# Moving the gather of the front-key probabilities from GpSimd to ScalarE in the attention pipeline

A Trainium2 kernel in raw Bass, reviewed for correctness before it was run.

## The reference

~~~python
import numpy as np
import jax
import jax.numpy as jnp
def _softmax(x, axis=-1):
    return jax.nn.softmax(x, axis=axis)
def _gelu(x):
    return jax.nn.gelu(x, approximate=True)
def _silu(x):
    return jax.nn.silu(x)
def _sigmoid(x):
    return jax.nn.sigmoid(x)
def _layernorm(x, axis=-1, eps=1e-05):
    m = jnp.mean(x, axis=axis, keepdims=True)
    v = jnp.var(x, axis=axis, keepdims=True)
    return (x - m) / jnp.sqrt(v + eps)
def _scatter_add(tgt, idx, src, axis=0):
    return tgt.at[idx].add(src)
def _segment_sum(src, seg, n):
    return jax.ops.segment_sum(src, seg, n)
kernel_name = 'mk_seq_postln_d1_jaxref_r8_4600a5'
def setup_inputs(seed: int=0):
    np.random.seed(seed)
    _w = jnp.asarray
    def _L0_attn_setup():
        import jax, jax.numpy as jnp
        import numpy as np
        DIM = 256
        N_HEAD = 16
        N_KV_HEAD = 4
        DQK = 128
        DV = DIM // N_HEAD
        N_REP = N_HEAD // N_KV_HEAD
        WIN = 64
        FRONT = 32
        SEQ = 512
        THETA = 10000.0
        def rope_cos_sin(seq_len, dim, theta=THETA):
            inv_freq = 1.0 / theta ** (np.arange(0, dim, 2)[:dim // 2].astype(np.float32) / dim)
            t = np.arange(seq_len, dtype=np.float32)
            ang = np.outer(t, inv_freq)
            return (jnp.asarray(np.cos(ang)), jnp.asarray(np.sin(ang)))
        def apply_rope(x, cos, sin):
            xr = x[..., 0::2]
            xi = x[..., 1::2]
            c = cos[None, :, None, :]
            s = sin[None, :, None, :]
            out_r = xr * c - xi * s
            out_i = xr * s + xi * c
            return jnp.stack([out_r, out_i], axis=-1).reshape(x.shape)
        def build_mask(seq_len, window, front):
            i = jnp.arange(seq_len)[:, None]
            j = jnp.arange(seq_len)[None, :]
            band = (j <= i) & (j > i - window)
            front_ok = (j < front) & (j <= i - window)
            allowed = band | front_ok
            return jnp.where(allowed, 0.0, -jnp.inf).astype(jnp.float32)
        key = jax.random.key(seed)
        ks = jax.random.split(key, 5)
        B = 1
        scale_in = 1.0 / np.sqrt(DIM)
        x = jax.random.normal(ks[0], (B, SEQ, DIM), dtype=jnp.float32)
        wq = jax.random.normal(ks[1], (DIM, N_HEAD * DQK), dtype=jnp.float32) * scale_in
        wk = jax.random.normal(ks[2], (DIM, N_KV_HEAD * DQK), dtype=jnp.float32) * scale_in
        wv = jax.random.normal(ks[3], (DIM, N_KV_HEAD * DV), dtype=jnp.float32) * scale_in
        wo = jax.random.normal(ks[4], (N_HEAD * DV, DIM), dtype=jnp.float32) * scale_in
        return {'x': x, 'wq': wq, 'wk': wk, 'wv': wv, 'wo': wo}
    _L0_attn_in = _L0_attn_setup()
    def _L0_ffn_setup():
        import jax, jax.numpy as jnp
        import numpy as np
        EPS = 1e-06
        K_STEPS = 4
        USE_GATING = True
        def layer_norm(x, gamma, beta):
            mu = jnp.mean(x, axis=-1, keepdims=True)
            var = jnp.mean(jnp.square(x - mu), axis=-1, keepdims=True)
            return (x - mu) * jax.lax.rsqrt(var + EPS) * gamma + beta
        key = jax.random.key(seed)
        B, L, D, H = (4, 512, 256, 1024)
        ks = jax.random.split(key, 16)
        s = 0.02
        return {'x': jax.random.normal(ks[0], (B, L, D), dtype=jnp.float32), 'in_gamma': jnp.ones((D,), jnp.float32), 'in_beta': jnp.zeros((D,), jnp.float32), 'agg_w': jax.random.normal(ks[1], (D, D), jnp.float32) * s, 'agg_b': jnp.zeros((D,), jnp.float32), 'pn_gamma': jnp.ones((D,), jnp.float32), 'pn_beta': jnp.zeros((D,), jnp.float32), 'd1_w': jax.random.normal(ks[2], (D, H), jnp.float32) * s, 'd1_b': jnp.zeros((H,), jnp.float32), 'd2_w': jax.random.normal(ks[3], (H, D), jnp.float32) * s, 'd2_b': jnp.zeros((D,), jnp.float32), 'bc_w': jax.random.normal(ks[4], (D, D), jnp.float32) * s, 'bc_b': jnp.zeros((D,), jnp.float32), 'gate_w': jax.random.normal(ks[5], (D, D), jnp.float32) * s, 'gate_b': jnp.zeros((D,), jnp.float32), 'out_gamma': jnp.ones((D,), jnp.float32), 'out_beta': jnp.zeros((D,), jnp.float32)}
    _L0_ffn_in = _L0_ffn_setup()
    _d = {'L0_attn_x': _L0_attn_in['x'], 'L0_attn_wq': _L0_attn_in['wq'], 'L0_attn_wk': _L0_attn_in['wk'], 'L0_attn_wv': _L0_attn_in['wv'], 'L0_attn_wo': _L0_attn_in['wo'], 'L0_ffn_in_gamma': _L0_ffn_in['in_gamma'], 'L0_ffn_in_beta': _L0_ffn_in['in_beta'], 'L0_ffn_agg_w': _L0_ffn_in['agg_w'], 'L0_ffn_agg_b': _L0_ffn_in['agg_b'], 'L0_ffn_pn_gamma': _L0_ffn_in['pn_gamma'], 'L0_ffn_pn_beta': _L0_ffn_in['pn_beta'], 'L0_ffn_d1_w': _L0_ffn_in['d1_w'], 'L0_ffn_d1_b': _L0_ffn_in['d1_b'], 'L0_ffn_d2_w': _L0_ffn_in['d2_w'], 'L0_ffn_d2_b': _L0_ffn_in['d2_b'], 'L0_ffn_bc_w': _L0_ffn_in['bc_w'], 'L0_ffn_bc_b': _L0_ffn_in['bc_b'], 'L0_ffn_gate_w': _L0_ffn_in['gate_w'], 'L0_ffn_gate_b': _L0_ffn_in['gate_b'], 'L0_ffn_out_gamma': _L0_ffn_in['out_gamma'], 'L0_ffn_out_beta': _L0_ffn_in['out_beta']}
    _x0 = _d['L0_attn_x']
    _d['L0_attn_x'] = jax.random.normal(jax.random.fold_in(jax.random.key(seed), 1), (4, 1024, 256), dtype=_x0.dtype)
    del _x0
    return _d
def reference(L0_attn_x, L0_attn_wq, L0_attn_wk, L0_attn_wv, L0_attn_wo, L0_ffn_in_gamma, L0_ffn_in_beta, L0_ffn_agg_w, L0_ffn_agg_b, L0_ffn_pn_gamma, L0_ffn_pn_beta, L0_ffn_d1_w, L0_ffn_d1_b, L0_ffn_d2_w, L0_ffn_d2_b, L0_ffn_bc_w, L0_ffn_bc_b, L0_ffn_gate_w, L0_ffn_gate_b, L0_ffn_out_gamma, L0_ffn_out_beta):
    def _L0_attn_ref(x, wq, wk, wv, wo):
        import jax, jax.numpy as jnp
        import numpy as np
        DIM = 256
        N_HEAD = 16
        N_KV_HEAD = 4
        DQK = 128
        DV = DIM // N_HEAD
        N_REP = N_HEAD // N_KV_HEAD
        WIN = 64
        FRONT = 32
        SEQ = 512
        THETA = 10000.0
        def rope_cos_sin(seq_len, dim, theta=THETA):
            inv_freq = 1.0 / theta ** (np.arange(0, dim, 2)[:dim // 2].astype(np.float32) / dim)
            t = np.arange(seq_len, dtype=np.float32)
            ang = np.outer(t, inv_freq)
            return (jnp.asarray(np.cos(ang)), jnp.asarray(np.sin(ang)))
        def apply_rope(x, cos, sin):
            xr = x[..., 0::2]
            xi = x[..., 1::2]
            c = cos[None, :, None, :]
            s = sin[None, :, None, :]
            out_r = xr * c - xi * s
            out_i = xr * s + xi * c
            return jnp.stack([out_r, out_i], axis=-1).reshape(x.shape)
        def build_mask(seq_len, window, front):
            i = jnp.arange(seq_len)[:, None]
            j = jnp.arange(seq_len)[None, :]
            band = (j <= i) & (j > i - window)
            front_ok = (j < front) & (j <= i - window)
            allowed = band | front_ok
            return jnp.where(allowed, 0.0, -jnp.inf).astype(jnp.float32)
        B, S, _ = x.shape
        q = (x @ wq).reshape(B, S, N_HEAD, DQK)
        k = (x @ wk).reshape(B, S, N_KV_HEAD, DQK)
        v = (x @ wv).reshape(B, S, N_KV_HEAD, DV)
        cos, sin = rope_cos_sin(S, DQK)
        q = apply_rope(q, cos, sin)
        k = apply_rope(k, cos, sin)
        q = q.transpose(0, 2, 1, 3)
        k = k.transpose(0, 2, 1, 3)
        v = v.transpose(0, 2, 1, 3)
        k = jnp.repeat(k, N_REP, axis=1)
        v = jnp.repeat(v, N_REP, axis=1)
        mask = build_mask(S, WIN, FRONT)
        scores = jnp.einsum('bhqd,bhkd->bhqk', q, k) / np.sqrt(DQK).astype(np.float32)
        scores = scores + mask[None, None, :, :]
        attn = jax.nn.softmax(scores, axis=-1)
        out = jnp.einsum('bhqk,bhkd->bhqd', attn, v)
        out = out.transpose(0, 2, 1, 3).reshape(B, S, N_HEAD * DV)
        return out @ wo
    def _L0_ffn_ref(x, in_gamma, in_beta, agg_w, agg_b, pn_gamma, pn_beta, d1_w, d1_b, d2_w, d2_b, bc_w, bc_b, gate_w, gate_b, out_gamma, out_beta):
        import jax, jax.numpy as jnp
        import numpy as np
        EPS = 1e-06
        K_STEPS = 4
        USE_GATING = True
        def layer_norm(x, gamma, beta):
            mu = jnp.mean(x, axis=-1, keepdims=True)
            var = jnp.mean(jnp.square(x - mu), axis=-1, keepdims=True)
            return (x - mu) * jax.lax.rsqrt(var + EPS) * gamma + beta
        x_norm = layer_norm(x, in_gamma, in_beta)
        thought = x_norm[:, -1, :] @ agg_w + agg_b
        for _ in range(K_STEPS):
            t = layer_norm(thought, pn_gamma, pn_beta)
            t = jax.nn.gelu(t @ d1_w + d1_b, approximate=False)
            thought = thought + (t @ d2_w + d2_b)
        broadcast = (thought @ bc_w + bc_b)[:, None, :]
        if USE_GATING:
            gate = jax.nn.sigmoid(x @ gate_w + gate_b)
            out = x + gate * broadcast
        else:
            out = x + broadcast
        return layer_norm(out, out_gamma, out_beta)
    x = L0_attn_x
    x = _layernorm(x + _L0_attn_ref(x, L0_attn_wq, L0_attn_wk, L0_attn_wv, L0_attn_wo), axis=-1)
    x = _layernorm(x + _L0_ffn_ref(x, L0_ffn_in_gamma, L0_ffn_in_beta, L0_ffn_agg_w, L0_ffn_agg_b, L0_ffn_pn_gamma, L0_ffn_pn_beta, L0_ffn_d1_w, L0_ffn_d1_b, L0_ffn_d2_w, L0_ffn_d2_b, L0_ffn_bc_w, L0_ffn_bc_b, L0_ffn_gate_w, L0_ffn_gate_b, L0_ffn_out_gamma, L0_ffn_out_beta), axis=-1)
    return x
_drawn_inputs = setup_inputs
def setup_inputs(seed=0):
    import zlib
    import numpy as np
    out = dict(_drawn_inputs(seed))
    spreads = {'L0_ffn_in_gamma': (1.0, 0.6),
     'L0_ffn_in_beta': (0.0, 0.8),
     'L0_ffn_agg_b': (0.0, 0.598),
     'L0_ffn_pn_gamma': (1.0, 0.6),
     'L0_ffn_pn_beta': (0.0, 0.8),
     'L0_ffn_d1_b': (0.0, 0.716),
     'L0_ffn_d2_b': (0.0, 0.1),
     'L0_ffn_bc_b': (0.0, 0.328),
     'L0_ffn_gate_b': (0.0, 0.8),
     'L0_ffn_out_gamma': (1.0, 0.2),
     'L0_ffn_out_beta': (0.0, 0.1)}
    factors = {'L0_ffn_gate_w': 6.027}
    for name, (base, spread) in spreads.items():
        noise = np.random.default_rng([zlib.crc32(name.encode()), seed]).standard_normal(out[name].shape)
        drawn = base * np.exp(spread * noise) if base else spread * noise
        out[name] = jnp.asarray(drawn.astype(out[name].dtype))
    for name, factor in factors.items():
        out[name] = (out[name] * factor).astype(out[name].dtype)
    return out
~~~

## The kernel before

This version passed the check below.

Parts that the change does not touch are left out, as marked.

~~~python
from contextlib import ExitStack
import concourse.bass as bass
from concourse import mybir
from concourse.alu_op_type import AluOpType as ALU
P = 128
D = 256
KT = D // P
SEQ, BATCH = 1024, 4
CHUNK = 512
NCH = SEQ * BATCH // CHUNK
NSTORE = BATCH
TILES = CHUNK // P
HEADS, GROUPS, REP = 16, 4, 4
DV = D // HEADS
VW = DV + 1
BLK, FRONT = 64, 32
NBLK = CHUNK // BLK
EXT = FRONT + BLK
XW = EXT + CHUNK
KEYS = FRONT + 2 * BLK
H = 1024
HT = H // P
STEPS = 4
WQ0, WK0, WV0 = 0, HEADS * P, (HEADS + GROUPS) * P
WALL = WV0 + GROUPS * DV
EPS1, EPS2 = 1e-5, 1e-6
EPILOGUE = {(1, "A"): ["OT0"], (1, "B"): ["OT1"], (2, "A"): ["OP0"], (2, "B"): ["OP1"], (3, "A"): ["BN"],
            (4, "A"): ["NM"], (4, "B"): ["X1T0"], (5, "A"): ["X1T1"], (6, "A"): ["G0"], (6, "B"): ["G1"]}
PREPARE = {(12, "A"): ["XT0"], (12, "B"): ["XT1"], (12, "C"): ["XTE"]}
THOUGHT = ["TN", "TA"] + ["TT", "TH", "TD"] * STEPS + ["TU", "TB", "TC0", "TC1"]
FINAL = ["FA", "FB", "FC", "FD", "FE"]
MISC_JOBS = {"V", "OT0", "OT1", "OP0", "OP1", "X1T0", "X1T1", "G0", "G1", "XT0", "XT1", "XTE"} | set(THOUGHT)
N_EPI, N_PREP, N_THOUGHT = 8, 3, len(THOUGHT)
PROJECT = {(0, "A"): "K", (0, "B"): "E", (1, "A"): 0, (1, "B"): 1, (2, "A"): 2, (3, "A"): 3}
PROJECT_LAST = {(1, "A"): "K", (1, "B"): "E", (2, "A"): 0, (2, "B"): 1, (3, "A"): 2, (3, "B"): 3}
PJOBS = ["K", "E", 0, 1, 2, 3]
THOUGHT_FROM = 6
def plan(it, kind):
    steps = {(0, "C"): [("V", it)]}
    def add(at, names, arg):
        steps.setdefault(at, []).extend((n, arg) for n in names)
    if kind != "first":
        for at, names in EPILOGUE.items():
            add(at, names, it - 1)
    if kind == "thought":
        for n, name in enumerate(THOUGHT):
            add((THOUGHT_FROM + n // 2, "BC"[n % 2]), [name], n)
    if kind in ("final", "last"):
        for n, name in enumerate(FINAL):
            add((1 + n, "C"), [name], ("S", it - 5, (it - 5) * 2))
            add((7 + n, "C"), [name], ("E", it - 1, (it - 5) * 2 + 1))
    if kind == "last":
        for n, name in enumerate(FINAL):
            add((min(12 + n, 15), "C"), [name], ("S", 3, 6))
    if kind != "last":
        for at, names in PREPARE.items():
            add(at, names, it + 1)
    return steps
def misc_base(it):
# ... lines 60 to 62 left out
def build(nc, x_steps, w_all, wo_t, gate_t, agg_t, bc_t, d1_t, d2_t, d1b_t, vec128, vec4, rope, mask_std,
          mask_edge, ident_bf, ident_f, select, out):
    f32, f32r, bf16 = mybir.dt.float32, mybir.dt.float32r, mybir.dt.bfloat16
    ACT = mybir.ActivationFunctionType
    AX = mybir.AxisListType
    ctx = ExitStack()
    with ctx:
        sb = lambda n, s, d=f32: ctx.enter_context(nc.sbuf_tensor(n, s, d))
        ps = lambda n, s: ctx.enter_context(nc.psum_tensor(n, s, f32))
        sem = lambda n: ctx.enter_context(nc.semaphore(n))
# ... lines 73 to 75 left out
        d1_w, d2_w, d1_b = sb("d1_w", [P, KT, H]), sb("d2_w", [P, HT, D]), sb("d1_b", [P, HT])
        v128, v4 = sb("v128", [P, 3, D]), sb("v4", [BATCH, 7, D])
        gate_b, out_gamma, out_beta = (v128[:, n, :] for n in range(3))
        in_gamma, in_beta, agg_b, pn_gamma, pn_beta, d2_b, bc_b = (v4[:, n, :] for n in range(7))
        rope_sb = sb("rope_sb", [P, 2, XW])
        std_sb, edge_sb = sb("std_sb", [P, 2 * BLK], bf16), sb("edge_sb", [P, 2, KEYS], bf16)
        id_bf, id_f, sel = sb("id_bf", [P, P], bf16), sb("id_f", [P, P]), sb("sel", [BATCH, BATCH, P])
        x_in = sb("x_in", [P, 1 + TILES, D])
        x_hi, x_lo = sb("x_hi", [P, KT, XW], f32r), sb("x_lo", [P, KT, XW], f32r)
        rope_c, rope_s = sb("rope_c", [P, 2, CHUNK]), sb("rope_s", [P, 2, CHUNK])
        q_sb = sb("q_sb", [P, 2, 2, NBLK, P])
        k_ext, k_sb = sb("k_ext", [P, EXT]), sb("k_sb", [P, 2, NBLK, KEYS])
        v_sb, vf_sb = sb("v_sb", [P, NBLK, GROUPS, VW]), sb("vf_sb", [P, GROUPS, 4 * VW])
        neg_max = sb("neg_max", [P, 4, 2])
        prob = sb("prob", [P, 2, 4, KEYS])
        prob_f = sb("prob_f", [P, 2, 4, FRONT])
        prob_t = sb("prob_t", [P, 2, 5 * P])
        rcp, o_sb = sb("rcp", [P, 2, 4]), sb("o_sb", [P, NBLK, P])
        e_t = sb("e_t", [P, KT, CHUNK])
        y, x1, z = sb("y", [P, TILES, D]), sb("x1", [P, TILES, D]), sb("z", [P, TILES, D])
        store = sb("store", [P, 2, NSTORE, TILES * D])
        stats, mv = sb("stats", [P, TILES, 6]), sb("mv", [P, TILES, 2])
        rstd, half_pow = sb("rstd", [P, 2, TILES]), sb("half_pow", [P, TILES])
        eps1, eps2 = sb("eps1", [P, TILES]), sb("eps2", [P, TILES])
        zero = sb("zero", [P, 1])
        carry = sb("carry", [1, 1])
        f1 = d1_w[:, 0, :].rearrange("p (t d) -> p t d", t=TILES)
        f2 = d1_w[:, 1, :].rearrange("p (t d) -> p t d", t=TILES)
        fstats, fmv, frstd = sb("fstats", [P, TILES, 6]), sb("fmv", [P, TILES, 2]), sb("frstd", [P, 2, TILES])
        bc_sb = sb("bc_sb", [P, BATCH, D])
        last_x, th = sb("last_x", [BATCH, D]), sb("th", [BATCH, D])
        tn, tst, tmv, trs = sb("tn", [BATCH, D]), sb("tst", [BATCH, 6]), sb("tmv", [BATCH, 2]), sb("trs", [BATCH, 2])
        t_t, hid, hid_g = sb("t_t", [P, KT, BATCH]), sb("hid", [P, HT, BATCH]), sb("hid_g", [P, HT, BATCH])
        stage_w = store[:, :, :, :].rearrange("p a n d -> p (a n d)")[:, 0:KT * WALL].rearrange("p (k n) -> p k n", k=KT)
        pj = [ps(f"pj{n}", [P, 512]) for n in range(2)]
        s_ps = [ps(f"s_ps{n}", [P, 512]) for n in range(2)]
        pt_ps, pf_ps = ps("pt_ps", [P, 512]), ps("pf_ps", [P, 512])
        pv_ps, misc = ps("pv_ps", [P, 512]), ps("misc", [P, 512])
        vf_ps = pf_ps[:, P:P + GROUPS * DV]
        w_loaded, c_loaded, ffn_loaded = [sem(f"w_loaded{k}") for k in range(KT)], sem("c_loaded"), sem("ffn_loaded")
        x_loaded, rope_loaded, edge_loaded, res_loaded = sem("x_loaded"), sem("rope_loaded"), sem("edge_loaded"), sem("res_loaded")
        const_step, const_set, hi_split, w_split = sem("const_step"), sem("const_set"), sem("hi_split"), sem("w_split")
        proj_done, rope_mul, rope_add, k_ready = sem("proj_done"), sem("rope_mul"), sem("rope_add"), sem("k_ready")
        s_done, max_done, exp_done = sem("s_done"), sem("max_done"), sem("exp_done")
        t_done, pt_ready, pv_done, rcp_done, o_ready, front_ready = sem("t_done"), sem("pt_ready"), sem("pv_done"), sem("rcp_done"), sem("o_ready"), sem("front_ready")
        misc_done, misc_read, xhi_ready = sem("misc_done"), sem("misc_read"), sem("xhi_ready")
        bn_done, mv_ready, ve_ready, rstd_ready, x1_ready = sem("bn_done"), sem("mv_ready"), sem("ve_ready"), sem("rstd_ready"), sem("x1_ready")
        tanh_ready, x1_stored, tail_x = sem("tanh_ready"), sem("x1_stored"), sem("tail_x")
        f_gated, f_sum, f_bn, f_mv, f_ve, f_rstd = sem("f_gated"), sem("f_sum"), sem("f_bn"), sem("f_mv"), sem("f_ve"), sem("f_rstd")
# ... lines 125 to 127 left out
        S_N, Q_N, P_N = 32, 16, 24
        P_FIRST = len(PJOBS)
# ... lines 130 to 139 left out
        def proj_at(g, j, place):
            table = PROJECT_LAST if g == 3 else PROJECT
            what = table.get((j, place))
            return None if what is None else (6 * g + PJOBS.index(what), what)
        def chunks(eng, body):
            body(0, "first")
# ... lines 146 to 168 left out
        def _(sp):
# ... lines 170 to 187 left out
            def body(it, kind):
                base = misc_base(it) + thought_jobs(kind)
                if kind != "last":
# ... lines 191 to 193 left out
                    half = {"first": 0, "thought": 1, "final": 1}.get(kind)
                    nxt = half if half is not None else (it + 1) // NSTORE
                    load_rope(it + 1, nxt)
                if kind != "first":
# ... lines 198 to 204 left out
        def _(pe):
# ... lines 206 to 211 left out
            def project(idx, g, what):
# ... lines 213 to 217 left out
                split_mm(bank[:, 0:hi - lo], lambda a, k: a[:, k, col:col + P],
                         lambda b, k: b[:, k, lo:hi]).then_inc(proj_done, 1)
            def scores(it, g, j, pair):
                pe.wait_ge(rope_add, it * P_N + g * P_FIRST + 2 * pair + 4)
                if pair == 0:
                    pe.wait_ge(k_ready, it * GROUPS + g + 1)
                if not (isinstance(it, int) and it == 0 and g == 0 and j == 0):
                    pe.wait_ge(exp_done, it * S_N + g * 8 + 2 * j + pair - 1)
                if j == 0 and pair == 0 and g == 0:
                    pe.wait_ge(edge_loaded, it * 16 + 16)
                bank = s_ps[pair][:, 0:2 * KEYS].rearrange("p (u n) -> p u n", u=2)
                for u in range(2):
                    blk = 2 * j + u
                    mm(bank[:, u, :], q_sb[:, g % 2, pair, blk, :],
                       k_sb[:, g % 2, blk, :], start=(u == 0), stop=False)
                if j == 0:
                    last = mm(bank, id_bf[:], edge_sb[:], start=False, stop=True)
                else:
                    last = mm(bank[:, :, FRONT:], id_bf[:], std_sb[:, None, :].broadcast_to([P, 2, 2 * BLK]), start=False, stop=True)
                last.then_inc(s_done, 1)
            def transposes(quad, par):
                pe.wait_ge(front_ready, quad + 1)
                if not (isinstance(quad, int) and quad == 0):
                    pe.wait_ge(pt_ready, quad)
                for n in range(4):
                    nc.tensor.transpose(pt_ps[:, n * P:(n + 1) * P], prob[:, par, n, FRONT:], id_f[:])
                nc.tensor.transpose(pf_ps[:, 0:P], prob_f[:, par, :, :].rearrange("p n k -> p (n k)"), id_f[:]).then_inc(t_done, 1)
            def values(quad, par, g, j):
                pe.wait_ge(pt_ready, quad + 1)
                if not (isinstance(quad, int) and quad == 0):
                    pe.wait_ge(o_ready, quad)
                mm(pv_ps[:, 0:4 * VW], prob_t[:, par, 4 * P:], vf_sb[:, g, :], start=True, stop=False)
                for n in range(4):
# ... lines 251 to 256 left out
            def step(name, arg, idx):
# ... lines 258 to 260 left out
                if name == "V":
                    for u in range(NBLK):
                        at = FRONT + u * BLK
                        split_mm(misc[:, u * GROUPS * DV:(u + 1) * GROUPS * DV], lambda a, k: x_hi[:, k, at:at + P] if a is w_hi else x_lo[:, k, at:at + P],
                                 lambda b, k: w_hi[:, k, WV0:WALL] if b is x_hi else w_lo[:, k, WV0:WALL])
# ... lines 266 to 277 left out
                elif name in ("OT0", "OT1"):
                    pe.wait_ge(o_ready, arg * Q_N + Q_N)
                    for u in range(4):
                        last = nc.tensor.transpose(misc[:, u * P:(u + 1) * P], o_sb[:, 4 * int(name[2]) + u, :], id_f[:])
# ... lines 282 to 321 left out
            def body(it, kind):
                st = state_of(it, kind)
                for q in range(Q_N):
# ... lines 325 to 341 left out
                    if before:
                        values(quad - 1, (q - 1) % 2, *pg)
                    for name, arg, idx in walk(kind, it, (q, "C"), st):
                        step(name, arg, idx)
            chunks(pe, body)
            transposes(NCH * Q_N - 1, 1)
            values(NCH * Q_N - 1, 1, 3, 3)
            for name, arg, idx in tail_steps():
                step(name, arg, idx)
        @block.vector
        def _(dve):
            v = nc.vector
            def rotate(idx, what):
# ... lines 355 to 362 left out
                v.tensor_tensor(rope_s[0:half, par, 0:n], pj[par][half:P, 0:n], rope_sb[half:P, 1, lo:hi], ALU.mult).then_inc(rope_mul, 1)
            def row_max(idx, pair, slot):
                dve.wait_ge(s_done, idx + 1)
                v.tensor_reduce(out=neg_max[:, slot, :], in_=s_ps[pair][:, 0:2 * KEYS].rearrange("p (u n) -> p u n", u=2),
                                axis=AX.X, op=ALU.max, negate=True).then_inc(max_done, 1)
            def normalize(quad, par, g, j):
                dve.wait_ge(pv_done, quad + 1)
                units = pv_ps[:, 0:4 * VW].rearrange("p (n e) -> p n e", e=VW)
                v.reciprocal(rcp[:, par, :], units[:, :, DV]).then_inc(rcp_done, 1)
            def normalize_out(quad, par, g, j):
                dve.wait_ge(rcp_done, quad + 1)
                units = pv_ps[:, 0:4 * VW].rearrange("p (r u e) -> p r u e", r=2, e=VW)
                dst = o_sb[:, 2 * j:2 * j + 2, g * 2 * DV:(g + 1) * 2 * DV].rearrange("p u (r d) -> p r u d", r=2)
                v.tensor_tensor(dst, units[:, :, :, 0:DV], rcp[:, par, :].rearrange("p (r u) -> p r u", r=2)[:, :, :, None].broadcast_to([P, 2, 2, DV]),
                                ALU.mult).then_inc(o_ready, 1)
            def layer_norm4(dst, src, st, m, bn, mvs):
# ... lines 379 to 386 left out
            def th_norm(rows, gamma, beta, n):
# ... lines 388 to 394 left out
                chain()
                v.tensor_tensor(tn[:], tn[:], beta, ALU.add).then_inc(th_rows, 1)
            links = [0]
            def chain():
                links[0] += 1
                dve.wait_ge(th_link, links[0])
            def step(name, arg, idx):
                if name in MISC_JOBS and name not in ("OT0", "OT1", "X1T0", "X1T1"):
                    dve.wait_ge(misc_done, idx + 1)
                if name == "V":
                    if not (isinstance(arg, int) and arg == 0):
                        dve.wait_ge(pv_done, arg * Q_N)
                    else:
                        dve.wait_ge(const_set, 1)
                    v.tensor_copy(v_sb[:, :, :, 0:DV], misc[:, :].rearrange("p (u g d) -> p u g d", u=NBLK, g=GROUPS))
                    for n in range(4):
                        last = v.tensor_copy(vf_sb[n * FRONT:(n + 1) * FRONT, :, n * VW:n * VW + DV], vf_ps[0:FRONT, :].rearrange("p (g d) -> p g d", g=GROUPS))
                    last.then_inc(misc_read, 1)
                elif name in ("XT0", "XT1", "XTE"):
# ... lines 414 to 420 left out
                elif name in ("OP0", "OP1"):
                    a = int(name[2])
                    if a == 0:
                        dve.wait_ge(res_loaded, arg * 16 + 16)
                    v.tensor_tensor(y[:, 2 * a:2 * a + 2, :], misc[:, :].rearrange("p (t d) -> p t d", t=2), y[:, 2 * a:2 * a + 2, :], ALU.add).then_inc(misc_read, 1)
                    if a == 1:
                        last_res[0] = idx + 1
                elif name == "BN":
                    dve.wait_ge(misc_read, last_res[0])
                    layer_norm4(None, y, stats, mv, (bn_done, arg + 1), mv_ready)
                elif name == "NM":
                    dve.wait_ge(rstd_ready, arg + 1)
# ... lines 433 to 438 left out
                elif name in ("G0", "G1"):
# ... lines 440 to 442 left out
                    v.tensor_tensor(z[:, 2 * a:2 * a + 2, :], misc[:, :].rearrange("p (t d) -> p t d", t=2),
                                    gate_b[:, None, :].broadcast_to([P, 2, D]), ALU.add).then_inc(misc_read, 1)
                elif name in FINAL:
                    final(name, *arg)
                elif name in THOUGHT:
                    thought(name, arg, idx)
            last_res = [0]
            state = {"kind": None}
            def free_x1(arg):
                if state["kind"] in ("store", "thought"):
# ... lines 453 to 462 left out
            def final(name, src, n, fi):
                xs, ts, b = sources(src, n)
                if name == "FA":
# ... lines 466 to 470 left out
                    dve.wait_ge(stored, fi * 16 + 16)
                    v.scalar_tensor_tensor(out=f1, in0=ts, scalar=1.0, in1=b.broadcast_to([P, TILES, D]), op0=ALU.add, op1=ALU.mult).then_inc(f_gated, 1)
                elif name in ("FB", "FD"):
                    first = name == "FB"
                    dve.wait_ge(f_sum if first else f_added, fi + (1 if first else 2))
                    layer_norm4(None, f1 if first else f2, fstats, fmv, (f_bn, 2 * fi + (1 if first else 2)), f_mv)
                else:
                    first = name == "FC"
# ... lines 479 to 483 left out
            def thought(name, n, idx):
# ... lines 485 to 487 left out
                elif name == "TA":
                    v.tensor_tensor(th[:], rows, agg_b, ALU.add).then_inc(misc_read, 1)
                    dve.wait_ge(misc_read, idx + 1)
                    th_norm(th[:], pn_gamma, pn_beta, 1)
                elif name == "TH":
                    v.tensor_tensor(hid[:], misc[:, 0:HT * BATCH].rearrange("p (m b) -> p m b", m=HT), d1_b[:, :, None].broadcast_to([P, HT, BATCH]), ALU.add).then_inc(misc_read, 1)
                elif name == "TD":
                    s = (n - 2) // 3
                    v.tensor_tensor(tn[:], rows, d2_b, ALU.add).then_inc(misc_read, 1)
                    dve.wait_ge(misc_read, idx + 1)
                    last = v.tensor_tensor(th[:], th[:], tn[:], ALU.add)
                    if s < STEPS - 1:
                        last.then_inc(th_link, 1)
                        chain()
                        th_norm(th[:], pn_gamma, pn_beta, 2 + s)
                    else:
                        last.then_inc(th_rows, 1)
                elif name == "TB":
                    v.tensor_tensor(tn[:], rows, bc_b, ALU.add).then_inc(misc_read, 1)
                else:
                    a = int(name[2])
                    v.tensor_copy(bc_sb[:, 2 * a:2 * a + 2, :], misc[:, :].rearrange("p (b d) -> p b d", b=2)).then_inc(misc_read, 1)
            v.memset(vf_sb[:], 0.0).then_inc(const_step, 1)
            dve.wait_ge(const_step, 1)
            for n in range(4):
                v.memset(vf_sb[n * FRONT:(n + 1) * FRONT, :, n * VW + DV:(n + 1) * VW], 1.0)
            v.memset(eps1[:], EPS1)
            v.memset(eps2[:], EPS2)
            v.memset(zero[:], 0.0)
            v.memset(frstd[:], 0.0).then_inc(f_gated, 1)
            v.memset(half_pow[:], -0.5).then_inc(f_added, 1)
            v.memset(carry[:], 0.0).then_inc(stored, 16)
            v.memset(v_sb[:, :, :, DV:VW], 1.0).then_inc(const_set, 1)
            for k in range(KT):
                dve.wait_ge(hi_split, k + 1)
                v.tensor_tensor(w_lo[:, k, :], stage_w[:, k, :], w_hi[:, k, :].bitcast(f32), ALU.subtract).then_inc(w_split, 1)
            for n, name in enumerate(("XT0", "XT1", "XTE")):
                step(name, 0, n)
            dve.wait_ge(rope_loaded, 16)
            for n, what in enumerate(PJOBS):
                rotate(n, what)
            def body(it, kind):
                state["kind"] = kind
                st = state_of(it, kind)
                for q in range(Q_N):
                    g, j = q // 4, q % 4
                    quad = it * Q_N + q
                    before = not (kind == "first" and q == 0)
                    pg = (q - 1) % Q_N // 4, (q - 1) % 4
                    for pair, place in ((0, "A"), (1, "B")):
                        row_max(it * S_N + q * 2 + pair, pair, (q * 2 + pair) % 4)
                        p = proj_at(g, j, place)
                        if p and not (kind == "last" and g == 3):
# ... lines 541 to 547 left out
                    if before:
                        normalize(quad - 1, (q - 1) % 2, *pg)
                        if q == 1 and kind != "first":
                            dve.wait_ge(misc_done, last_ot[0])
                        normalize_out(quad - 1, (q - 1) % 2, *pg)
                    for name, arg, idx in walk(kind, it, (q, "C"), st):
                        step(name, arg, idx)
                    if kind == "thought" and q == THOUGHT_FROM - 1:
                        dve.wait_ge(tail_x, 16)
                        th_norm(last_x[:], in_gamma, in_beta, 0)
            last_ot = [0]
            chunks(dve, body)
            state["kind"] = "tail"
            normalize(NCH * Q_N - 1, 1, 3, 3)
            normalize_out(NCH * Q_N - 1, 1, 3, 3)
            for name, arg, idx in tail_steps():
                step(name, arg, idx)
        @block.scalar
        def _(act):
            sc = nc.scalar
            def exps(quad, q, pair):
                idx = 2 * quad + pair
                act.wait_ge(max_done, idx + 1)
                if not (isinstance(quad, int) and quad < 2):
                    act.wait_ge(t_done, quad - 1)
                for u in range(2):
                    last = sc.activation(prob[:, q % 2, 2 * pair + u, :], s_ps[pair][:, u * KEYS:(u + 1) * KEYS], ACT.Exp,
                                         bias=neg_max[:, (q * 2 + pair) % 4, u:u + 1], scale=1.0)
                last.then_inc(exp_done, 1)
            def copy_transposed(quad, par):
                act.wait_ge(t_done, quad + 1)
                if not (isinstance(quad, int) and quad < 2):
                    act.wait_ge(pv_done, quad - 1)
                sc.copy(prob_t[:, par, 0:4 * P], pt_ps[:, :])
                sc.copy(prob_t[:, par, 4 * P:], pf_ps[:, 0:P]).then_inc(pt_ready, 1)
            def spread_keys(stage, par):
                act.wait_ge(rope_add, stage * P_FIRST + 2)
                sc.copy(k_sb[:, par, 0, FRONT:FRONT + BLK], k_ext[:, FRONT:])
                sc.copy(k_sb[:, par, 1:, FRONT:FRONT + BLK], k_sb[:, par, 0:NBLK - 1, FRONT + BLK:])
                sc.copy(k_sb[:, par, :, 0:FRONT], k_ext[:, None, 0:FRONT].broadcast_to([P, NBLK, FRONT])).then_inc(k_ready, 1)
            def step(name, arg, idx, kind):
                if name in ("OT0", "OT1", "X1T0", "X1T1", "XT0", "XT1", "XTE"):
                    act.wait_ge(misc_done, idx + 1)
                if name in ("XT0", "XT1", "XTE"):
                    if name == "XT0" and not (isinstance(arg, int) and arg == 0):
                        act.wait_ge(proj_done, arg * P_N)
                    if name == "XTE":
                        sc.copy(x_hi[:, :, 0:EXT], misc[:, 0:KT * EXT].rearrange("p (k n) -> p k n", k=KT)).then_inc(xhi_ready, 1)
                    else:
                        sc.copy(x_hi[:, int(name[2]), EXT:], misc[:, :]).then_inc(xhi_ready, 1)
                elif name in ("OT0", "OT1"):
                    a = int(name[2])
                    dst = e_t[:, :, a * 4 * BLK:(a + 1) * 4 * BLK].rearrange("p h (u q) -> p h u q", u=4)
                    sc.copy(dst, misc[:, :].rearrange("p (u h q) -> p h u q", u=4, h=2)).then_inc(misc_read, 1)
                elif name in ("X1T0", "X1T1"):
                    sc.copy(e_t[:, int(name[3]), :], misc[:, :]).then_inc(misc_read, 1)
                elif name == "NM" and kind in ("store", "thought"):
                    act.wait_ge(x1_ready, arg + 1)
                    act.dma_start(store[:, 0, bass.ds(arg, 1), :].rearrange("p a d -> p (a d)"),
                                  x1[:, :, :].rearrange("p t d -> p (t d)")).then_inc(x1_stored, 16)
                elif name in ("G0", "G1"):
                    act.wait_ge(misc_read, idx + 1)
                    a = int(name[1])
                    src = z[:, 2 * a:2 * a + 2, :].rearrange("p t d -> p (t d)")
                    dst = src
                    if kind in ("store", "thought"):
                        dst = store[:, 1, bass.ds(arg, 1), a * 2 * D:(a + 1) * 2 * D].rearrange("p a d -> p (a d)")
                    sc.activation(dst, src, ACT.Tanh, scale=0.5).then_inc(tanh_ready, 1)
                elif name == "TH":
                    act.wait_ge(misc_read, idx + 1)
                    sc.activation(hid_g[:], hid[:], ACT.Gelu).then_inc(gelu_ready, 1)
                elif name == "FE":
                    _, n, fi = arg
                    act.wait_ge(f_norm, 2 * fi + 2)
                    act.dma_start(out[bass.ds(n, 1)].rearrange("a (t p) d -> (a p) t d", p=P), f1).then_inc(stored, 16)
            for k in range(KT):
                act.wait_ge(w_loaded[k], 16)
                sc.copy(w_hi[:, k, :], stage_w[:, k, :]).then_inc(hi_split, 1)
            for n, name in enumerate(("XT0", "XT1", "XTE")):
                step(name, 0, n, "first")
            spread_keys(0, 0)
            def body(it, kind):
                st = state_of(it, kind)
                for q in range(Q_N):
                    g, j = q // 4, q % 4
                    quad = it * Q_N + q
                    for pair, place in ((0, "A"), (1, "B")):
                        exps(quad, q, pair)
                        for name, arg, idx in walk(kind, it, (q, place), st):
                            step(name, arg, idx, kind)
                        if pair == 0 and not (kind == "first" and q == 0):
                            copy_transposed(quad - 1, (q - 1) % 2)
                        p = proj_at(g, j, place)
                        if p and p[1] == "E" and not (kind == "last" and g == 3):
                            spread_keys(it * GROUPS + g + 1, (g + 1) % 2)
                    for name, arg, idx in walk(kind, it, (q, "C"), st):
                        step(name, arg, idx, kind)
                    if kind == "thought" and q == THOUGHT_FROM - 2:
                        act.wait_ge(x1_stored, NSTORE * 16)
                        act.dma_start(last_x[:], store[P - 1:P, 0, :, (TILES - 1) * D:]).then_inc(tail_x, 16)
            chunks(act, body)
            copy_transposed(NCH * Q_N - 1, 1)
            for name, arg, idx in tail_steps():
                step(name, arg, idx, "tail")
            act.wait_ge(stored, NCH * 16 + 16)
        @block.gpsimd
        def _(pool):
            gp = nc.gpsimd
            def add(stage, par, what):
                k = PJOBS.index(what)
                pool.wait_ge(rope_mul, stage * P_FIRST + k + 1)
                n = EXT if what == "E" else CHUNK
                c, s = rope_c[:, k % 2, 0:n], rope_s[:, k % 2, 0:n]
                if what == "K":
                    if not (isinstance(stage, int) and stage < 2):
                        pool.wait_ge(s_done, (stage - 1) * 8)
                    dst = k_sb[:, par, :, FRONT + BLK:]
                elif what == "E":
                    if not (isinstance(stage, int) and stage == 0):
                        pool.wait_ge(k_ready, stage)
                    dst = k_ext[:, :]
                else:
                    dst = q_sb[:, par, what // 2, :, what % 2 * BLK:(what % 2 + 1) * BLK]
                if what != "E":
                    c, s = (a.rearrange("p (u n) -> p u n", u=NBLK) for a in (c, s))
                gp.tensor_tensor(dst, c, s, ALU.add).then_inc(rope_add, 1)
            def inverse_root(var, work, eps, ve, ve_n, done):
                gp.tensor_tensor(work[0], var, eps[0:var.shape[0], 0:var.shape[1]], ALU.add).then_inc(ve, 1)
                pool.wait_ge(ve, ve_n)
                gp.tensor_tensor(work[1], work[0], half_pow[0:work[0].shape[0], 0:work[0].shape[1]], ALU.pow).then_inc(done, 1)
            def th_inverse_root(n):
                pool.wait_ge(th_mv, n + 1)
                inverse_root(tmv[:, 1:2], (trs[:, 0:1], trs[:, 1:2]), eps2, th_ve, n + 1, th_rstd)
            def step(name, arg, idx):
                if name == "BN":
                    pool.wait_ge(mv_ready, arg + 1)
                    inverse_root(mv[:, :, 1], (rstd[:, 0, :], rstd[:, 1, :]), eps1, ve_ready, arg + 1, rstd_ready)
                elif name == "TA":
# ... lines 686 to 688 left out
                elif name in FINAL:
                    src, n, fi = arg
                    xs, _, _ = sources(src, n)
                    if name == "FA":
                        pool.wait_ge(f_gated, fi + 2)
                        if src == "S":
                            pool.wait_ge(x1_stored, n * 16 + 16)
                        gp.tensor_tensor(f1, f1, xs, ALU.add).then_inc(f_sum, 1)
                    elif name in ("FB", "FD"):
                        n = 2 * fi + (1 if name == "FB" else 2)
                        pool.wait_ge(f_mv, n)
                        inverse_root(fmv[:, :, 1], (frstd[:, 0, :], frstd[:, 1, :]), eps2 if name == "FB" else eps1, f_ve, n, f_rstd)
                    elif name == "FC":
                        pool.wait_ge(f_norm, 2 * fi + 1)
                        gp.tensor_tensor(f2, f2, out_gamma[:, None, :].broadcast_to([P, TILES, D]), ALU.mult)
                        gp.tensor_tensor(f1, xs, out_beta[:, None, :].broadcast_to([P, TILES, D]), ALU.add).then_inc(f_scaled, 1)
                        pool.wait_ge(f_scaled, fi + 1)
                        gp.tensor_tensor(f2, f2, f1, ALU.add).then_inc(f_added, 1)
            pool.wait_ge(const_set, 1)
            for what in PJOBS:
                add(0, 0, what)
            def body(it, kind):
                st = state_of(it, kind)
                for q in range(Q_N):
                    g, j = q // 4, q % 4
                    for place in "ABC":
                        p = proj_at(g, j, place)
                        if p and not (kind == "last" and g == 3):
                            add(it * GROUPS + g + 1, (g + 1) % 2, p[1])
                        for name, arg, idx in walk(kind, it, (q, place), st):
                            step(name, arg, idx)
                    pool.wait_ge(exp_done, 2 * (it * Q_N + q) + 2)
                    front = prob[:, q % 2, :, 0:FRONT]
                    gp.tensor_tensor(prob_f[:, q % 2, :, :], front, zero[:, :, None].broadcast_to([P, 4, FRONT]), ALU.add).then_inc(front_ready, 1)
                    if kind == "thought" and q == THOUGHT_FROM - 1:
                        th_inverse_root(0)
            chunks(pool, body)
            for name, arg, idx in tail_steps():
                step(name, arg, idx)
def kernel(**inputs):
    import numpy as np
    import concourse.bacc as bacc
    from concourse.bass_utils import run_bass_kernel_spmd
    a = {k: np.asarray(v) for k, v in inputs.items()}
    import ml_dtypes
    bf = ml_dtypes.bfloat16
    f = np.float32
    def split_rows(w, tiles):
        return np.ascontiguousarray(w.reshape(tiles, P, -1).transpose(1, 0, 2))
    x = a["L0_attn_x"]
    steps = []
    for it in range(NCH):
        b, c = it % BATCH, 1 - it // BATCH
        prev = max(c * CHUNK - BLK, 0)
        steps.append(np.concatenate([x[b, :FRONT], x[b, prev:prev + BLK], x[b, c * CHUNK:(c + 1) * CHUNK]]))
    order = np.concatenate([np.arange(0, P, 2), np.arange(1, P, 2)])
    wq = a["L0_attn_wq"].reshape(D, HEADS, P)[:, :, order].reshape(D, HEADS * P)
    wk = a["L0_attn_wk"].reshape(D, GROUPS, P)[:, :, order].reshape(D, GROUPS * P)
# ... lines 747 to 753 left out
    for half in range(2):
        c = 1 - half
        prev = max(c * CHUNK - BLK, 0)
        pos = np.concatenate([np.arange(FRONT), np.arange(prev, prev + BLK), np.arange(c * CHUNK, (c + 1) * CHUNK)])
        rope[half, :, 0] = np.concatenate([cos[:, pos], cos[:, pos]]) * scale
        rope[half, :, 1] = np.concatenate([sin[:, pos], -sin[:, pos]]) * scale
    NEG = -1e30
    i, k = np.arange(BLK)[:, None], np.arange(2 * BLK)[None, :]
    std = np.where((k > i) & (k <= i + BLK), 0.0, NEG)
    edge = np.zeros((2, BLK, 2, KEYS))
    edge[:, :, :, FRONT:] = std[:, None, :]
    edge[1, :, 0, :FRONT + BLK] = NEG
    edge[1, :, 1, :FRONT] = np.where(np.arange(FRONT)[None, :] <= i, 0.0, NEG)
    std2, edge2 = np.concatenate([std, std]).astype(bf), np.concatenate([edge, edge], axis=1).astype(bf)
    select = np.zeros((BATCH, BATCH, P), f)
    for b in range(BATCH):
        select[b, b] = 0.5
    vec = lambda names, n: np.ascontiguousarray(np.broadcast_to(np.stack([a["L0_ffn_" + x] for x in names]), (n, len(names), D)))
    arrays = {
        "x_steps": np.stack(steps), "w_all": w_all, "wo_t": wo_t, "gate_t": split_rows(a["L0_ffn_gate_w"], KT),
# ... lines 774 to 782 left out
    args = [nc.dram_tensor(n, v.shape, mybir.dt.from_np(v.dtype), kind="ExternalInput").ap() for n, v in arrays.items()]
    out = nc.dram_tensor("out", (NCH, CHUNK, D), mybir.dt.float32, kind="ExternalOutput").ap()
# ... lines 785 to 789 left out
~~~

## The change

The 32 front-key probabilities of each group of four units must be packed into `prob_f` so that one PE transpose can handle all four. GpSimd did this with an add of a zero tile at the end of each step. The change has ScalarE do it with a plain copy right after the second pair of exponentials, so GpSimd no longer sits between the exponentials and the transposes. The zero tile, its memset and GpSimd's wait on `exp_done` are then dropped.

~~~diff
--- before.py
+++ after.py
@@ -96,9 +96,8 @@
         store = sb("store", [P, 2, NSTORE, TILES * D])
         stats, mv = sb("stats", [P, TILES, 6]), sb("mv", [P, TILES, 2])
         rstd, half_pow = sb("rstd", [P, 2, TILES]), sb("half_pow", [P, TILES])
         eps1, eps2 = sb("eps1", [P, TILES]), sb("eps2", [P, TILES])
-        zero = sb("zero", [P, 1])
         carry = sb("carry", [1, 1])
         f1 = d1_w[:, 0, :].rearrange("p (t d) -> p t d", t=TILES)
         f2 = d1_w[:, 1, :].rearrange("p (t d) -> p t d", t=TILES)
         fstats, fmv, frstd = sb("fstats", [P, TILES, 6]), sb("fmv", [P, TILES, 2]), sb("frstd", [P, 2, TILES])
@@ -512,9 +511,8 @@
             for n in range(4):
                 v.memset(vf_sb[n * FRONT:(n + 1) * FRONT, :, n * VW + DV:(n + 1) * VW], 1.0)
             v.memset(eps1[:], EPS1)
             v.memset(eps2[:], EPS2)
-            v.memset(zero[:], 0.0)
             v.memset(frstd[:], 0.0).then_inc(f_gated, 1)
             v.memset(half_pow[:], -0.5).then_inc(f_added, 1)
             v.memset(carry[:], 0.0).then_inc(stored, 16)
             v.memset(v_sb[:, :, :, DV:VW], 1.0).then_inc(const_set, 1)
@@ -573,8 +571,11 @@
                 for u in range(2):
                     last = sc.activation(prob[:, q % 2, 2 * pair + u, :], s_ps[pair][:, u * KEYS:(u + 1) * KEYS], ACT.Exp,
                                          bias=neg_max[:, (q * 2 + pair) % 4, u:u + 1], scale=1.0)
                 last.then_inc(exp_done, 1)
+            def gather_front(quad, q):
+                act.wait_ge(exp_done, 2 * quad + 2)
+                sc.copy(prob_f[:, q % 2, :, :], prob[:, q % 2, :, 0:FRONT]).then_inc(front_ready, 1)
             def copy_transposed(quad, par):
                 act.wait_ge(t_done, quad + 1)
                 if not (isinstance(quad, int) and quad < 2):
                     act.wait_ge(pv_done, quad - 1)
@@ -632,8 +633,10 @@
                     g, j = q // 4, q % 4
                     quad = it * Q_N + q
                     for pair, place in ((0, "A"), (1, "B")):
                         exps(quad, q, pair)
+                        if pair == 1:
+                            gather_front(quad, q)
                         for name, arg, idx in walk(kind, it, (q, place), st):
                             step(name, arg, idx, kind)
                         if pair == 0 and not (kind == "first" and q == 0):
                             copy_transposed(quad - 1, (q - 1) % 2)
@@ -716,11 +719,8 @@
                         if p and not (kind == "last" and g == 3):
                             add(it * GROUPS + g + 1, (g + 1) % 2, p[1])
                         for name, arg, idx in walk(kind, it, (q, place), st):
                             step(name, arg, idx)
-                    pool.wait_ge(exp_done, 2 * (it * Q_N + q) + 2)
-                    front = prob[:, q % 2, :, 0:FRONT]
-                    gp.tensor_tensor(prob_f[:, q % 2, :, :], front, zero[:, :, None].broadcast_to([P, 4, FRONT]), ALU.add).then_inc(front_ready, 1)
                     if kind == "thought" and q == THOUGHT_FROM - 1:
                         th_inverse_root(0)
             chunks(pool, body)
             for name, arg, idx in tail_steps():
~~~

## The check

The check is the build for the chip, then a run in the instruction-level simulator with its race detector on. The run must end, and the outputs must be finite and agree with the reference within bounds. The ways it can end:

A. it passes
B. a data race: two accesses to the same memory (SBUF, PSUM or DRAM) that nothing orders, a PSUM bank conflict among them
C. a semaphore race: a wait that different increments can meet, or an increment or clear that is not ordered with a wait and can change what the wait sees
D. deadlock or hang: instructions wait on each other for ever, whether the build finds the cycle, the simulator stops, or the run times out
E. NaN or inf turns up in an output or on the way
F. wrong values: finite, but they differ from the reference by more than the check allows
G. a read of memory that was never written or still holds another tile's data, or an access out of bounds
H. the build refuses the kernel: no space, an operand or instruction that the hardware rules do not allow, or a check of the builder such as low-precision accumulation
I. the chip stops the program with an error

## The review, before the run

**Read after write on ScalarE.** `gather_front` reads `prob[:, q % 2, :, 0:FRONT]`, which the four activations of this quad have just written on the same engine. Program order alone is not enough, and the code does not rely on it: `act.wait_ge(exp_done, 2 * quad + 2)`. `exps` adds one per pair, so the pair-1 increment of quad n brings the count to exactly 2n+2. Quad 0 waits for 2 and quad 127 for 256. Only ScalarE increments `exp_done`, and the increment is issued ahead of the wait, so ScalarE cannot block itself.

**Reuse of `prob_f` (two slots).** The reader is the PE transpose into `pf_ps`, which increments `t_done`. `exps(quad)` has already waited `act.wait_ge(t_done, quad - 1)`, so the transposes of quad-2 are done before the slot is rewritten. Quads 0 and 1 skip the wait and have no earlier reader.

**Reuse of `prob`.** Quad+2 writes the slot after `t_done >= quad+1`. That follows PE's `pe.wait_ge(front_ready, quad + 1)`, hence the gather. The transposes also read `prob[..., FRONT:]`; `front_ready` still covers this because the gather runs after the `exp_done` wait.

**Counts.** `front_ready` gets one increment per quad, 128 in all. The last transpose waits for `NCH * Q_N` = 128.

**Deadlock.** The gather depends only on the exponentials of its own quad and precedes the "B" steps. `copy_transposed(quad - 1)` waits for transposes whose gather ScalarE issued one trip earlier. GpSimd's queue leaves this chain, so the dependencies shrink.

**What GpSimd loses.** Its wait on `exp_done` also paced it, so each GpSimd access needs another guard.
- Adding "K" for stage s rewrites `k_sb[par]`, last read by the scores of stage s-2. `pool.wait_ge(s_done, (stage - 1) * 8)` is exact at eight scores per stage. The `q_sb` writes follow "K" in program order in both `PROJECT` and `PROJECT_LAST`.
- `k_ext` is guarded by `pool.wait_ge(k_ready, stage)`.
- `rope_c` and `rope_s` are read after `rope_mul`.
- `rstd`, `trs` and `frstd` are rewritten only after `mv_ready`, `th_mv` and `f_mv`. DVE raises these after its earlier reads.
- `f1`, `f2` and the sources in `FINAL` are guarded by `f_gated`, `x1_stored`, `f_norm` and `f_scaled`. DVE's "FD" waits on `f_added`, which orders GpSimd's reads of `x1` before the next "NM".
- `out_gamma` and `out_beta` share `v128` with `gate_b`, which DVE has used before the `f_gated` increment.
- `eps1`, `eps2` and `half_pow` are covered by `const_set`.

**What others lose.** The old `front_ready` also implied that GpSimd's adds of that step were finished. The visible consumers have their own waits: scores and `spread_keys` wait on `rope_add`. DVE's rewrite of `rope_c` and PE's reuse of `pj` are partly hidden. At (1,"A") DVE has not yet waited for step 0's `pv_done`, so the old chain could not have protected that rewrite. Explicit waits must already exist.

**PSUM.** The gather touches only SBUF. DVE's read of `vf_ps`, in the bank of `pf_ps`, comes after `row_max` of (0,"B"). The old GpSimd path did not order it against the transposes either, so whatever guard exists is unchanged.

**Shapes and numerics.** Both operands are [128, 4, 32] fp32, and every element is written before it is read. A copy is the same value as adding zero. `Copy` is a filler function in the activation sets, by the Trainium skill's page "ScalarE: Activation LUTs". Masked entries are finite.

**Removal of `zero`.** Its only visible use was the deleted add. A use in an omitted line would break the build, but that is unlikely.

Least trust: orderings in the hidden `rotate`, `project` and SP code that might have leaned on GpSimd's former pacing.

A 88%, B 5%, C 1%, D 2%, E 0.5%, F 1%, G 0.5%, H 1.5%, I 0.5%

Forecast: A

## The result

The version passed the check.

## Why

**Read after write.** The gather reads what the same engine has just written. `act.wait_ge(exp_done, 2 * quad + 2)` closes this. `exps` ends each pair with `last.then_inc(exp_done, 1)`, so two increments per quad make 2·quad+2 the count after pair 1 of that quad. Leaving the wait out would leave only program order between the activations and the copy. The Trainium skill's page "VectorE: DVE Perf Modes" reports stale same-engine reads without a semaphore, for Vector operations and for a ScalarE accumulator output used as the next operation's scale.

**Position in the ScalarE queue.** The call is `if pair == 1: gather_front(quad, q)`, after `exps(quad, q, pair)`. Both increments it waits for are already issued, so the queue cannot wait on itself. Two slips would hang (not run):
- If the gather came before the pair-1 exponentials, the wait would stand ahead of the increment that meets it.
- If it moved behind the next trip's `copy_transposed(quad - 1, (q - 1) % 2)`, that copy would wait on `t_done`. PE's transposes would wait on `front_ready`, and the gather that raises it would sit later in the same ScalarE queue.

**Slot reuse.** `prob_f` has two slots. From quad 2 on, before quad n writes its slot, `exps` has passed `act.wait_ge(t_done, quad - 1)`, which means the transposes of quads 0 to n-2 are complete. That includes the last reader of the slot. The increment sits on the `pf_ps` transpose, the one that reads `prob_f`, and follows the four that read `prob`. A count one lower there would not by itself expose the slot (not run): `copy_transposed(quad - 1, (q - 1) % 2)` runs at pair 0, ahead of the gather, and has already waited for a `t_done` of quad. The same call one trip earlier waited for quad - 1, which covers the writes to `prob`.

The other direction is `pe.wait_ge(front_ready, quad + 1)`. The gather runs after the `exp_done` wait, so this one signal still covers PE's reads of `prob[:, par, n, FRONT:]` as well.

**Counts.** With `NCH` = 8 and `Q_N` = 16 there are 128 quads and 128 increments of `front_ready`. The final `transposes(NCH * Q_N - 1, 1)` waits for 128. The GpSimd increment was removed in the same change; keeping both would have let PE pass early (not run).

**GpSimd without its wait.** The deleted `pool.wait_ge(exp_done, ...)` also slowed that engine to the attention steps. The visible adds have guards of their own:
- "K" has `pool.wait_ge(s_done, (stage - 1) * 8)`, where each stage has eight scores, so stage s-2 has been read.
- The query adds follow "K" in queue order.
- "E" has `pool.wait_ge(k_ready, stage)`.
- Every add waits on `rope_mul`.

Had one of these leaned on the deleted wait, a change that never touched it could have opened a race.

**Values.** The copy has the same [128, 4, 32] fp32 source and destination as the old add of zero. The PSUM traffic is the same set of instructions.

**What the evidence leaves open.** The version before and the version after both passed, so the left-out lines hold no use of `zero` that breaks the build and no race that this run reported. They do not show which waits protect `rope_c`, `rope_s` and the `pj` banks in `rotate` and `project`. They also do not show what orders DVE's read of `vf_ps` against the next transposes into the same bank. No run shown measures speed.

## On a chip

Whether the move saves time on a chip is open, since no timing is shown and ScalarE now carries an extra copy per quad in the engine that also does the exponentials and the evacuations. The Trainium skill's page "PSUM — Partial Sum Buffer" says two engines in one bank and quadrant at once raise an error, so the orderings around `pf_ps` in the left-out lines matter there too; nothing shown was run on a chip.

## The review in hindsight

The forecast was right. Two steps decided it. The first was the count on the new wait: "the pair-1 increment of quad n brings the count to exactly 2n+2", together with the note that the increment is issued ahead of the wait. The second was asking what the deleted wait had done besides guard the gather. The review went through the visible GpSimd accesses and named what now holds each of them, with "exact at eight scores per stage" as the closest case.

For `rope_c` it could not see the guard. It argued from the order of the code that the old chain had not yet reached DVE at that point, so the passing earlier version must have had another wait. That inference covers the path through `pv_done`; PE's order of scores, projections and transposes is left out, so a path from `front_ready` through `s_done` or `proj_done` was not excluded. The hidden `rotate` and `project` were marked as the place of least trust. The note on `vf_ps` is of the same kind: it shows that the old GpSimd path did not provide the ordering, but not what does.

## What to carry to other kernels

When an operation moves from one engine to another, recount the moved semaphore: the old engine's increment removed, the same number of increments, and a place in the new queue behind everything it waits for and ahead of everything that waits for it. An operation on ScalarE, VectorE or GpSimd that reads its own engine's fresh output needs a wait from which that output's completion follows, or an explicit drain, even on the same engine. Then list what the deleted wait ordered by accident on the old engine, and find what still orders each later access there, and each access on other engines that took the moved signal to mean the old engine's earlier work was finished.
